# A change to a kernel

A Trainium2 kernel in raw Bass. Each change is traced through the code before it is run; then its result is given, and at the end why.

## The inputs

The reference program's inputs, by name, type and shape:

~~~text
x: float32 [4, 1024, 256]
ctx_768: float32 [4, 64, 192]
mask_BxS2_bk0: bool [4, 64]
L0_attn_W_charge: float32 [1, 256]
L0_attn_b_charge: float32 [1]
L0_attn_W_shell: float32 [64, 256]
L0_attn_b_shell: float32 [64]
L0_attn_omega: float32 [32, 64]
L0_attn_rff_bias: float32 [32]
L0_attn_W_combine: float32 [64, 320]
L0_attn_W_v: float32 [256, 256]
L0_attn_b_v: float32 [256]
L0_attn_W_out: float32 [256, 256]
L0_attn_b_out: float32 [256]
L0_attn_log_temp: float32 []
L0_xattn_W_q: float32 [256, 512]
L0_xattn_W_k: float32 [192, 512]
L0_xattn_W_v: float32 [192, 512]
L0_xattn_W_o: float32 [512, 256]
L0_xattn_b_o: float32 [256]
L0_ffn_Wr: float32 [256, 8]
L0_ffn_br: float32 [8]
L0_ffn_W1: float32 [8, 256, 1024]
L0_ffn_b1: float32 [8, 1024]
L0_ffn_W2: float32 [8, 1024, 256]
L0_ffn_b2: float32 [8, 256]
L1_attn_w_q: float32 [16, 64, 256]
L1_attn_w_k: float32 [16, 64, 256]
L1_attn_w_v: float32 [16, 64, 256]
L1_attn_w_o: float32 [256, 1024]
L1_xattn_Wq: float32 [256, 256]
L1_xattn_bq: float32 [256]
L1_xattn_Wkv: float32 [512, 192]
L1_xattn_bkv: float32 [512]
L1_xattn_Wo: float32 [256, 256]
L1_xattn_bo: float32 [256]
L1_ffn_w_gate: float32 [1024, 256]
L1_ffn_w_up: float32 [1024, 256]
L1_ffn_w_down: float32 [256, 1024]
~~~

## The kernel

This version passes the check below. Parts that the changes do not touch are left out, as marked.

~~~python
from contextlib import ExitStack
import math
import concourse.bass as bass
from concourse import mybir
P = 128
B, T, D = 4, 1024, 256
NT = T // P
DC = D // P
HALF = 512
CTX, CK = 192, 64
SHELL, RFF, ORDERS, COMB = 64, 32, 5, 64
FF = 1024
# ... lines 13 to 16 left out
SD = 64
HP = 8
NPH = 6
NQ = HP // 2
# ... lines 21 to 40 left out
def decoder_kernel(nc, a, out):
    ctx = ExitStack()
    with ctx:
# ... lines 44 to 49 left out
        xn = sb("xn", [P, NT, D])
# ... lines 51 to 116 left out
        S = arena([
# ... lines 118 to 123 left out
            ("s_lqk", [P, HP, 2, DC * P], F32), ("s_lqkh", [P, HP, 2, DC * P], F32R),
            ("s_lv", [P, NQ, DC, 2 * P], F32), ("s_lvh", [P, NQ, DC, 2 * P], F32R), ("s_lsq", [P, NQ, DC, 2 * P], F32)])
# ... lines 126 to 158 left out
        L = arena([
# ... lines 160 to 164 left out
            ("l_w", [P, 2, 2, 2, DC, P], F32R), ("l_wv", [P, 2, DC, 2 * P], F32R), ("l_wo", [P, 2, D], F32)])
# ... lines 166 to 200 left out
        def f32(ap):
            return ap.bitcast(F32)
# ... lines 203 to 645 left out
        def x_pe_kv(pe, cr, b):
            _, wk, wv, _, _, _, _ = cross_w(cr)
            pe.wait_ge(s_ctx, b * 48 + 48)
            for j, w in enumerate((wk, wv)):
# ... lines 650 to 721 left out
        def x_pe(pe, cr, b):
# ... lines 723 to 726 left out
            else:
                pe.wait_ge(*lower(b, ("B", 0, 1)))
# ... lines 729 to 883 left out
                        tok = slice(t * P, (t + 1) * P)
                        last = mm3(pe, o, M["m_hh"][:, f, tok], M["m_hl"][:, f, tok], M["m_w2h"][:, f, :], M["m_w2l"][:, f, :],
                                   f == 0, f == FC - 1)
                    last.then_inc(m_sem["dn"], 1)
        def m_a(s, b):
            for f in range(2):
                if f == 0:
                    s.wait_ge(m_sem["w1a"], b * 16 + 16)
                else:
                    s.wait_ge(m_sem["w1"], b * 48 + 48)
                s.copy(M["m_w1h"][:, :, f * HALF:(f + 1) * HALF], M["m_w1"][:, :, f * HALF:(f + 1) * HALF]).then_inc(m_sem["w1h"], 1)
            s.wait_ge(m_sem["w2"], b * 16 + 16)
            s.copy(M["m_w2h"][:], M["m_w2"][:]).then_inc(m_sem["w2h"], 1)
            for n in range(2 * FC):
                s.wait_ge(m_sem["up"], b * 2 * FC + n + 1)
                if n >= 2:
                    s.wait_ge(m_sem["hl"], b * 2 * FC + n - 1)
                s.activation(M["m_h"][:, n % 2, :], ps[:, n % 4, :], ACT.Relu, bias=M["m_b1"][:, n % FC:n % FC + 1]).then_inc(m_sem["h"], 1)
        def m_v(v, b):
            v.wait_ge(m_sem["mean"], b + 1)
            v.tensor_scalar(M["m_mean"][:], ps[:, 0:2, 0], 1.0 / T, None, ALU.mult).then_inc(m_sem["meanv"], 1)
            v.wait_ge(m_sem["sc"], b + 1)
            v.tensor_tensor(M["m_sc"][:], ps[0:1, 2, 0:EXPERTS], br[:], ALU.add)
            v.drain()
            v.max(M["m_top"][:], M["m_sc"][:])
            v.drain()
            v.max_index(M["m_idx"][:], M["m_top"][:], M["m_sc"][:]).then_inc(m_sem["idx"], 1)
        def m_v_expert(v, b):
            ln_lo(v, b, 2)
            for f in range(2):
                cols = slice(f * HALF, (f + 1) * HALF)
                v.wait_ge(m_sem["w1h"], b * 2 + f + 1)
                v.tensor_tensor(M["m_w1l"][:, :, cols], M["m_w1"][:, :, cols], f32(M["m_w1h"][:, :, cols]), ALU.subtract).then_inc(m_sem["w1l"], 1)
            v.wait_ge(m_sem["w2h"], b + 1)
            v.tensor_tensor(M["m_w2l"][:], M["m_w2"][:], f32(M["m_w2h"][:]), ALU.subtract).then_inc(m_sem["w2l"], 1)
            v.wait_ge(s_xb, b * 4 + 3)
            for n in range(2 * FC):
                v.wait_ge(m_sem["h"], b * 2 * FC + n + 1)
                if n == FC:
                    v.wait_ge(m_sem["dn"], b * NT + 4)
                v.tensor_copy(M["m_hh"][:, n % FC, :], M["m_h"][:, n % 2, :]).then_inc(m_sem["hh"], 1)
                v.wait_ge(m_sem["hh"], b * 2 * FC + n + 1)
                v.tensor_tensor(M["m_hl"][:, n % FC, :], M["m_h"][:, n % 2, :], f32(M["m_hh"][:, n % FC, :]), ALU.subtract).then_inc(m_sem["hl"], 1)
                if n % FC == FC - 1:
                    for t in range(4):
                        k = n // FC * 4 + t
                        v.wait_ge(m_sem["dn"], b * NT + k + 1)
                        v.tensor_tensor(x[:, k, :], x[:, k, :], ps[:, 4 + k % 2, 0:D], ALU.add).then_inc(s_xu, 1)
                        ln_step(v, b, 3, x, k)
        def m_g(g, b):
            g.wait_ge(s_xn, b * (NPH * NT) + 3 * NT)
            g.wait_ge(m_sem["w1"], b * 48 + 48)
            g.tensor_tensor(x[:], x[:], M["m_b2"][:].unsqueeze(1).to_broadcast([P, NT, D]), ALU.add).then_inc(s_xb, 1)
        def m_sp(sp, b):
            sp.wait_ge(m_sem["idx"], b + 1)
            sp.sem_inc(m_sem["seen"], 1)
            e = sp.value_load(M["m_idx"][0:1, 0:1], min_val=0, max_val=EXPERTS - 1)
            sp.dma_start(M["m_w1"][:, :, 0:HALF], a["m_w1"][bass.ds(e, 1), :, 0:HALF].rearrange("o (c p) f -> p (o c) f", p=P)).then_inc(m_sem["w1a"], 16)
            sp.dma_start(M["m_w1"][:, :, HALF:FF], a["m_w1"][bass.ds(e, 1), :, HALF:FF].rearrange("o (c p) f -> p (o c) f", p=P)).then_inc(m_sem["w1"], 16)
            sp.dma_start(M["m_b1"][:], a["m_b1"][bass.ds(e, 1)].rearrange("o p f -> p (o f)")).then_inc(m_sem["w1"], 16)
            sp.dma_start(M["m_b2"][:], a["m_b2"][bass.ds(e, 1)].to_broadcast([P, D])).then_inc(m_sem["w1"], 16)
            sp.dma_start(M["m_w2"][:], a["m_w2"][bass.ds(e, 1)].rearrange("o (c p) f -> p (o c) f", p=P)).then_inc(m_sem["w2"], 16)
        ORDER = (7, 0, 6, 1, 5, 2, 4, 3)
        SLOT = tuple(ORDER.index(i) for i in range(NT))
        bl1 = [(h, i) for h in range(2) for i in ORDER]
        NB1 = len(bl1)
        NB = NB1 * HP
        l_sem = {k: sem(f"l_{k}") for k in (
            "w0", "w1", "wv", "wod",
            "made", "upper", "lower", "dup0", "dup1",
            "score", "max", "exp", "rc",
            "hi", "lo", "pt0", "pt1", "pt2", "pt3", "pv",
            "o", "wo", "zero")}
        q_ = l_sem
        def own(h):
            return (slice(0, 64), slice(64, 128)) if h == 0 else (slice(64, 128), slice(0, 64))
        def halves(hf):
            return slice(hf * HALF, (hf + 1) * HALF)
        CONTEXT = {0: ("C", 0, 0), 4: ("M", 0, 0), 5: ("M", 0, 1), 6: ("M", 1, 0), 7: ("M", 1, 1),
                   8: ("U", 0, 0), 9: ("U", 0, 1), 10: ("U", 0, 2), 11: ("U", 0, 3), 12: ("B", 0, 0), 13: ("B", 0, 1)}
# ... lines 964 to 980 stand in the diff
        LAST_BANK = {("T", HP - 1, 0): 7, ("T", HP - 1, 1): 6}
        order_of_tasks = list(FIRST_BANK) + [t for j in range(HP) for k in range(NB1) for t in [l_tasks(j, k)] if t] + list(LAST_BANK)
        in_bank5 = [t for t in order_of_tasks if t not in LAST_BANK]
        def counted(kinds):
            return {t: n + 1 for n, t in enumerate(t for t in order_of_tasks if t[0] in kinds)}
        N_MADE, N_UPPER, N_LOWER = counted("KQVTOCMUB"), counted("KQVTMUB"), counted("KQVOCMUB")
        def made(b, t):
            return q_["made"], b * len(N_MADE) + N_MADE[t]
        def upper(b, t):
            return q_["upper"], b * len(N_UPPER) + N_UPPER[t]
        def lower(b, t):
            return q_["lower"], b * len(N_LOWER) + N_LOWER[t]
        def l_bank(t):
            return {**FIRST_BANK, **LAST_BANK}.get(t, 5)
        def l_ring(k):
            return (k // 2) % 2
        def l_banks(k):
            first = 2 * l_ring(k) if k % 2 == 0 else 4
            return ps[:, first:first + 2 - k % 2, :].rearrange("p a b -> p (a b)")
        def l_numer(k):
            return (L["l_pb"] if k % 2 == 0 else L["l_ps"])[:, l_ring(k), :]
        def l_parts(k):
            return (L["l_phb"] if k % 2 == 0 else L["l_phs"])[:, l_ring(k), :]
        def l_turned(k):
            return (L["l_ptb"] if k % 2 == 0 else L["l_pts"])[:, l_ring(k), :, :]
        l_oT = xin[:].rearrange("p (n t) d -> p n (t d)", n=2)
        l_o = xn[:].rearrange("p t d -> p (t d)")[:, 0:T].rearrange("p (s e) -> p s e", e=P)
        l_kC = xn[:].rearrange("p t d -> p (t d)")[:, T:2 * T].rearrange("p (c w) -> p c w", c=2)
        l_bias = X2["e_b2"]
        l_x = xn[:].rearrange("p t d -> p (t d)")[:, T:2 * T].bitcast(F32R)
        def turned(b, g):
            return q_[f"pt{g % 4}"], (b * (NB // 4) + g // 4 + 1) * 16
        def l_make(pe, b, t):
            kind, n, g = t
# ... lines 1015 to 1027 stand in the diff
                        last = mm3(pe, bank[:, u * 2 * P:(u + 1) * 2 * P], xTh[:, c, tok], xTl[:, c, tok],
                                   L["l_wv"][:, 0, c, :], L["l_wv"][:, 1, c, :], c == 0, c == DC - 1)
            elif kind == "T":
                pe.wait_ge(q_["o"], b * 4 * HP + 4 * n + 4)
                for u in range(4):
                    last = pe.transpose(bank[:, u * P:(u + 1) * P], l_o[:, SLOT[4 * g + u], :], idf[:])
            elif kind == "C":
                pe.wait_ge(s_ctx, b * 48 + 48)
                for m, w in enumerate((x1_wk, x1_wv)):
                    for c in range(2):
                        o = bank[:, (2 * m + c) * CK:(2 * m + c + 1) * CK]
                        pe.matmul(o, w[:, 0, c * P:(c + 1) * P], ctxT[:, 0, :], start=True, stop=False)
                        last = pe.matmul(o, w[0:64, 1, c * P:(c + 1) * P], ctxT[0:64, 1, :], start=False, stop=True)
            elif kind == "M":
                pe.wait_ge(*lower(b, ("C", 0, 0)))
                last = pe.matmul(bank, x1_wq[:, g, n * P:(n + 1) * P], l_kC[:, g, :], start=True, stop=True)
            elif kind == "U":
                for u in range(2):
                    m = 2 * g + u
                    c, off = 2 * m // 8, 2 * m % 8 * CK
                    last = pe.matmul(bank[:, u * D:(u + 1) * D], X1["c_vC"][:, c, off:off + P], x1_wo[:, c, :], start=True, stop=True)
            elif kind == "B":
                last = pe.matmul(bank, x1_bqb[:, g, :], l_kC[:, g, :], start=True, stop=True)
            else:
                if g == 0:
                    pe.wait_ge(q_["wod"], (b * NQ + n + 1) * 16)
                    pe.wait_ge(*upper(b, ("T", 2 * n + 1, 1)))
                for u in range(2):
                    tok = slice((2 * g + u) * P, (2 * g + u + 1) * P)
                    for m in range(2):
                        last = pe.matmul(bank[:, u * D:(u + 1) * D], l_oT[:, m, tok], L["l_wo"][:, m, :], start=m == 0, stop=m == 1)
            return last
        def l_score(pe, b, g):
            j, k = g // NB1, g % NB1
            h, i = bl1[k]
            n = (i + 1) * P
            if i == NT - 1:
                pe.wait_ge(*lower(b, ("Q", j, 1)))
                pe.wait_ge(q_[f"dup{h}"], (b * HP + j + 1) * 32)
            if k % 2 == 0 and g >= 4:
                pe.wait_ge(q_["exp"], b * NB + g - 3)
            if k % 2 == 1 and g >= 2:
                pe.wait_ge(q_["exp"], b * NB + g - 1)
            if g == 0:
                pe.wait_ge(q_["zero"], b * 4 + 4)
                pe.wait_ge(*lower(b, ("V", 0, 1)))
            s = l_banks(k)
            q = L["l_q"][:, j % 2, h, i * P:(i + 1) * P]
            for c0 in range(0, n, HALF):
                c1 = min(n, c0 + HALF)
                pe.matmul(s[:, c0:c1], q, L["l_k1"][:, h, c0:c1], start=True, stop=False)
                pe.matmul(s[:, c0:c1], q, L["l_k2"][:, j % 2, h, c0:c1], start=False, stop=c1 < n)
            pe.matmul(s[:, n - P:n], idb[:], causal[:], start=False, stop=True).then_inc(q_["score"], 1)
        def l_pv(pe, b, g):
            j, k = g // NB1, g % NB1
            h, i = bl1[k]
            if k == 0 and j % 2 == 0:
                pe.wait_ge(*lower(b, ("V", j // 2, 3)))
            if k % 4 == 0 and g >= 8:
                pe.wait_ge(q_["o"], b * 4 * HP + g // 4 - 1)
            pe.wait_ge(*turned(b, g))
            o = ps[:, 6 + k // 4 % 2, (k % 4) * SD:(k % 4 + 1) * SD]
            cols = slice((j % 2) * P + h * SD, (j % 2) * P + (h + 1) * SD)
            products = [(0, 0), (0, 1), (1, 0)]
            for m in range(i + 1):
                for n, (pp, vv) in enumerate(products):
                    last = pe.matmul(o, l_turned(k)[:, pp * (i + 1) + m, :], L["l_v"][:, (j // 2) % 2, vv, m, cols],
                                     start=m == 0 and n == 0, stop=m == i and n == len(products) - 1)
            last.then_inc(q_["pv"], 1)
        def l_pe(pe, b):
            pe.wait_ge(s_lo, ln_done(b, 3))
            for t in FIRST_BANK:
                l_make(pe, b, t).then_inc(q_["made"], 1)
            for g in range(AHEAD):
                l_score(pe, b, g)
            for g in range(NB):
                if g + AHEAD < NB:
                    l_score(pe, b, g + AHEAD)
                t = l_tasks(g // NB1, g % NB1)
                if t:
                    before = in_bank5[in_bank5.index(t) - 1]
                    if before[0] == "T":
                        pe.wait_ge(*upper(b, before))
                    else:
                        pe.wait_ge(*lower(b, before))
                    l_make(pe, b, t).then_inc(q_["made"], 1)
                l_pv(pe, b, g)
        def l_pe_end(pe, b):
            for t in LAST_BANK:
                l_make(pe, b, t).then_inc(q_["made"], 1)
            pe.wait_ge(q_["wod"], (b * NQ + NQ) * 16)
            pe.wait_ge(*upper(b, ("T", HP - 1, 1)))
            for g in range(4):
# ... lines 1121 to 1123 left out
                for u in range(2):
                    tok = slice((2 * g + u) * P, (2 * g + u + 1) * P)
                    for m in range(2):
                        last = pe.matmul(bank[:, u * D:(u + 1) * D], l_oT[:, m, tok], L["l_wo"][:, m, :], start=m == 0, stop=m == 1)
                last.then_inc(q_["wo"], 1)
        def l_exp(s, b, g):
            j, k = g // NB1, g % NB1
            h, i = bl1[k]
            n = (i + 1) * P
            s.wait_ge(q_["max"], b * NB + g + 1)
            if g >= 4:
                s.wait_ge(q_["lo"], b * NB + g - 3)
            if g >= NB1 and k % 4 == 0:
                s.wait_ge(q_["rc"], b * 4 * HP + (g - NB1) // 4 + 1)
            s.activation(l_numer(k)[:, 0:n], l_banks(k)[:, 0:n], ACT.Exp, bias=nmax[:, k % 4:k % 4 + 1],
                         accum_out=lsum[:, h, k % NT:k % NT + 1]).then_inc(q_["exp"], 1)
        def l_make_upper(s, b, t):
            kind, n, g = t
            bank = ps[:, l_bank(t), :]
            s.wait_ge(*made(b, t))
            if kind == "K":
                if n >= 1 and g == 0:
                    s.wait_ge(q_["dup0"], (b * HP + n) * 32)
                    s.wait_ge(q_["dup1"], (b * HP + n) * 32)
                last = s.copy(l_x[:, halves(g)], bank)
            elif kind == "Q":
                for h in range(2):
                    mine, _ = own(h)
                    last = s.activation(L["l_q"][mine, n % 2, h, halves(g)], bank[mine, :], ACT.Copy, scale=0.125)
            elif kind == "M":
                last = s.activation(X1["c_mh"][:, n, halves(g)], bank, ACT.Copy, scale=0.25)
            elif kind == "U":
                last = s.copy(X1["c_uh"][:, 2 * g:2 * g + 2, :].rearrange("p j d -> p (j d)"), bank)
            elif kind == "B":
                s.activation(l_bias[:, halves(g)], bank, ACT.Copy, scale=0.25)
                s.drain()
                last = s.activation(bank, bank, ACT.Copy, scale=rowd[:, 1:2])
            elif kind == "V":
                last = s.copy(L["l_v"][:, n % 2, 0, 2 * g:2 * g + 2, :].rearrange("p t e -> p (t e)"), bank)
            else:
                last = s.copy(l_oT[:, n % 2, halves(g)], bank)
            last.then_inc(q_["upper"], 1)
        def l_a(s, b):
            for t in FIRST_BANK:
                l_make_upper(s, b, t)
            for g in range(AHEAD - 1):
                l_exp(s, b, g)
            for g in range(NB):
                if g + AHEAD - 1 < NB:
                    l_exp(s, b, g + AHEAD - 1)
                t = l_tasks(g // NB1, g % NB1)
                if t and t[0] not in "OC":
                    l_make_upper(s, b, t)
            for t in LAST_BANK:
                l_make_upper(s, b, t)
        def l_max(v, b, g):
            k = g % NB1
            n = (bl1[k][1] + 1) * P
            v.wait_ge(q_["score"], b * NB + g + 1)
            v.tensor_reduce(nmax[:, k % 4:k % 4 + 1], l_banks(k)[:, 0:n], AX.X, ALU.max, negate=True).then_inc(q_["max"], 1)
        def l_lower(v, b, g):
            k = g % NB1
            n = (bl1[k][1] + 1) * P
            v.wait_ge(q_["hi"], b * NB + g + 1)
            v.tensor_tensor(l_parts(k)[:, n:2 * n], l_numer(k)[:, 0:n], l_parts(k)[:, 0:n], ALU.subtract).then_inc(q_["lo"], 1)
        def l_finish(v, b, f):
            j, h, half = f // 4, f // 2 % 2, f % 2
            four = slice(4 * half, 4 * half + 4)
            v.wait_ge(q_["exp"], b * NB + 4 * f + 4)
            v.reciprocal(recs[:, h, four], lsum[:, h, four]).then_inc(q_["rc"], 1)
            v.wait_ge(q_["rc"], b * 4 * HP + f + 1)
            v.wait_ge(q_["pv"], b * NB + 4 * f + 4)
            if f % 4 == 0 and j >= 1:
                v.wait_ge(*made(b, ("T", j - 1, 1)))
            v.tensor_tensor(l_o[:, four, h * SD:(h + 1) * SD], ps[:, 6 + half, 0:4 * SD].rearrange("p (i d) -> p i d", d=SD),
                            recs[:, h, four].unsqueeze(2).to_broadcast([P, 4, SD]), ALU.mult).then_inc(q_["o"], 1)
        def l_make_lower(v, b, t):
            kind, n, g = t
            bank = ps[:, l_bank(t), :]
            if kind == "O":
                v.wait_ge(*made(b, t))
                two = x[:, 2 * g:2 * g + 2, :].rearrange("p t d -> p (t d)")
                v.scalar_tensor_tensor(out=two, in0=bank, scalar=vsc[:, 1:2], in1=two, op0=ALU.mult, op1=ALU.add).then_inc(q_["lower"], 1)
                return
            if kind == "C":
                v.wait_ge(*made(b, t))
                for c in range(2):
                    v.tensor_scalar(X1["c_kT"][:, c, :], bank[:, c * CK:(c + 1) * CK], x1_bk[:, c:c + 1], None, ALU.add)
                    v.tensor_scalar(X1["c_vT"][:, c, :], bank[:, (2 + c) * CK:(3 + c) * CK], x1_bv[:, c:c + 1], None, ALU.add)
                v.drain()
                for src, dst in ((X1["c_kT"], l_kC), (X1["c_vT"], X1["c_vC"])):
                    for c in range(2):
                        last = v.tensor_tensor(dst[:, c, :].rearrange("p (h k) -> p h k", k=CK), src[:, c, :].unsqueeze(1).to_broadcast([P, 8, CK]),
                                               blk1[:].unsqueeze(2).to_broadcast([P, 8, CK]), ALU.mult)
                last.then_inc(q_["lower"], 1)
                return
            v.wait_ge(*upper(b, t))
            if kind == "M":
                last = v.scalar_tensor_tensor(out=X1["c_ml"][:, n, halves(g)], in0=bank, scalar=0.25, in1=f32(X1["c_mh"][:, n, halves(g)]),
                                              op0=ALU.mult, op1=ALU.subtract)
            elif kind == "U":
                two = slice(2 * g, 2 * g + 2)
                last = v.tensor_tensor(X1["c_ul"][:, two, :].rearrange("p j d -> p (j d)"), bank,
                                       f32(X1["c_uh"][:, two, :]).rearrange("p j d -> p (j d)"), ALU.subtract)
            elif kind == "B":
                last = v.scalar_tensor_tensor(out=l_bias[:, halves(g)], in0=f32(l_bias[:, halves(g)]), scalar=rowd[:, 0:1], in1=bank,
                                              op0=ALU.mult, op1=ALU.add)
            elif kind == "K":
                for h in range(2):
                    mine, _ = own(h)
                    last = v.tensor_tensor(L["l_k2"][mine, n % 2, h, halves(g)], bank[mine, :], f32(l_x[mine, halves(g)]), ALU.subtract)
            elif kind == "Q":
                for h in range(2):
                    mine, other = own(h)
                    last = v.scalar_tensor_tensor(out=L["l_q"][other, n % 2, h, halves(g)], in0=bank[mine, :], scalar=0.125,
                                                  in1=f32(L["l_q"][mine, n % 2, h, halves(g)]), op0=ALU.mult, op1=ALU.subtract)
            else:
                last = v.tensor_tensor(L["l_v"][:, n % 2, 1, 2 * g:2 * g + 2, :].rearrange("p t e -> p (t e)"), bank,
                                       L["l_v"][:, n % 2, 0, 2 * g:2 * g + 2, :].rearrange("p t e -> p (t e)"), ALU.subtract)
            last.then_inc(q_["lower"], 1)
        def l_v(v, b):
            for t in FIRST_BANK:
                l_make_lower(v, b, t)
            for g in range(AHEAD):
                l_max(v, b, g)
                if g >= 2:
                    l_lower(v, b, g - 2)
            for g in range(NB):
                if g + AHEAD < NB:
                    l_max(v, b, g + AHEAD)
                t = l_tasks(g // NB1, g % NB1)
                if t and t[0] != "T":
                    l_make_lower(v, b, t)
                if g + AHEAD - 2 < NB:
                    l_lower(v, b, g + AHEAD - 2)
                if g % 4 == 0 and g:
                    l_finish(v, b, g // 4 - 1)
            l_finish(v, b, 4 * HP - 1)
        def l_v_end(v, b):
            for t in range(NT):
                v.wait_ge(q_["wo"], b * 4 + t // 2 + 1)
                v.scalar_tensor_tensor(out=x[:, t, :], in0=ps[:, 7 - (t // 2) % 2, (t % 2) * D:(t % 2 + 1) * D], scalar=vsc[:, 1:2],
                                       in1=x[:, t, :], op0=ALU.mult, op1=ALU.add).then_inc(s_xu, 1)
                ln_step(v, b, 4, x, t)
            v.sem_inc(s_used, 1)
        def l_g(g, b):
            g.wait_ge(s_xn, b * (NPH * NT) + 4 * NT)
            for n in range(2):
                for h in range(2):
                    _, other = own(h)
                    g.tensor_tensor(L["l_k2"][other, n, h, :], decay[other, :], decay[other, :], ALU.subtract).then_inc(q_["zero"], 1)
                    g.wait_ge(q_["zero"], b * 4 + 2 * n + h + 1)
            for n in range(NB):
                k = n % NB1
                cols = (bl1[k][1] + 1) * P
                g.wait_ge(q_["exp"], b * NB + n + 1)
                g.sem_inc(m_sem["seen"], 1)
                if n >= 4:
                    g.wait_ge(*turned(b, n - 4))
                    g.sem_inc(m_sem["seen"], 1)
                g.tensor_copy(l_parts(k)[:, 0:cols], l_numer(k)[:, 0:cols]).then_inc(q_["hi"], 1)
        def l_flip(sp, b, g):
            k = g % NB1
            i = bl1[k][1]
            sp.wait_ge(q_["lo"], b * NB + g + 1)
            if g >= 4:
                sp.wait_ge(q_["pv"], b * NB + g - 3)
            sp.dma_start_transpose(l_turned(k)[:, 0:2 * (i + 1), :], l_parts(k)[:, 0:2 * (i + 1) * P]).then_inc(q_[f"pt{g % 4}"], 16)
        def l_dup(sp, b, j, h):
            mine, _ = own(h)
            sp.wait_ge(*upper(b, ("K", j, 1)))
            if j >= 1:
# ... lines 1296 to 1312 stand in the diff
            for g in range(4):
                l_flip(sp, b, g)
            for g in range(NB):
# ... lines 1316 to 1332 stand in the diff
        def psb(bank):
            return ps[:, bank, :].bitcast(BF16)
        def g_pe(pe, b, more):
            def turn_x(g):
                pe.wait_ge(g_sem["xq"], b * 2 + g + 1)
                o = psb(6 + g)
                for c in range(DC):
                    for t in range(4):
                        last = pe.transpose(o[:, c * HALF + t * P:c * HALF + (t + 1) * P], G["g_xq"][:, 4 * g + t, c * P:(c + 1) * P], idb[:])
                last.then_inc(g_sem["tp"], 1)
            def updown(t):
                tok = slice(t * P, (t + 1) * P)
                for m, w in ((0, wg_q), (1, wu_q)):
                    if t >= 1:
                        pe.wait_ge(g_sem["si" if m == 0 else "gh"], b * NT + t)
                    for n in range(2):
                        for c in range(DC):
                            last = pe.matmul(ps[:, 2 * m + n, :], G["g_xT"][:, c, tok], w[:, c, n * HALF:(n + 1) * HALF],
                                             start=c == 0, stop=c == DC - 1)
                    last.then_inc(g_sem["gt" if m == 0 else "up"], 1)
            def turn(t):
                pe.wait_ge(g_sem["hq"], b * NT + t + 1)
                if t >= 1:
                    pe.wait_ge(g_sem["hT"], b * NT + t)
                for f in range(FC):
                    last = pe.transpose(psb(4)[:, f * P:(f + 1) * P], G["g_hq"][:, t % 2, f * P:(f + 1) * P], idb[:])
                last.then_inc(g_sem["ht"], 1)
            def down(t):
                pe.wait_ge(g_sem["hT"], b * NT + t + 1)
                if t >= 1:
                    pe.wait_ge(s_xu, b * (NPH * NT) + 5 * NT + t)
                for f in range(FC):
                    last = pe.matmul(ps[:, 5, 0:D], G["g_hT"][:, t % 2, f * P:(f + 1) * P], wd_q[:, f, :], start=f == 0, stop=f == FC - 1)
                last.then_inc(g_sem["dn"], 1)
            if more:
                pe.wait_ge(C1.s["sm"], b * NT + NT)
                x_pe_kv(pe, C0, b + 1)
            turn_x(0)
            pe.wait_ge(g_sem["xT"], b * 2 + 1)
            if more:
                pe.wait_ge(C0.s["kvT"], (b + 1) * 2 + 2)
            updown(0)
            turn_x(1)
            updown(1)
            pe.wait_ge(g_sem["xT"], b * 2 + 2)
            for t in range(NT):
                if t + 2 < NT:
                    updown(t + 2)
                turn(t)
                if more and t < NT - 1:
                    if t == 6:
                        pe.wait_ge(g_sem["gh"], b * NT + NT)
                    f_pe(pe, b + 1, t)
                down(t)
                if more and t == NT - 1:
                    pe.wait_ge(s_xu, b * (NPH * NT) + NPH * NT)
                    f_pe(pe, b + 1, t)
            if more:
                f_pe(pe, b + 1, NT)
        def g_v(v, b, more):
            for g in range(2):
                four = slice(4 * g, 4 * g + 4)
                v.drain()
                v.tensor_reduce(G["g_amx"][:, four], xn[:, four, :], AX.X, ALU.max, apply_absolute_value=True)
                v.drain()
                v.tensor_scalar(G["g_inv"][:, four], G["g_amx"][:, four], EPS, 1.0 / 127.0, ALU.max, ALU.mult)
                v.drain()
                v.reciprocal(G["g_s"][:, four], G["g_inv"][:, four])
                v.tensor_scalar(G["g_ig"][:, four], G["g_inv"][:, four], wsc[:, 0:1], None, ALU.mult)
                v.tensor_scalar(G["g_iu"][:, four], G["g_inv"][:, four], wsc[:, 1:2], None, ALU.mult)
                v.drain()
                for t in range(4 * g, 4 * g + 4):
                    v.tensor_scalar(G["g_t"][:, t, :], xn[:, t, :], G["g_s"][:, t:t + 1], MAGIC, ALU.mult, ALU.add)
                v.drain()
                v.tensor_scalar(G["g_xq"][:, four, :], G["g_t"][:, four, :], MAGIC, 127.0, ALU.subtract, ALU.min).then_inc(g_sem["xq"], 1)
            def hidden(t):
                v.wait_ge(g_sem["up"], b * NT + t + 1)
                v.wait_ge(g_sem["si"], b * NT + t + 1)
                if t >= 2:
                    v.wait_ge(g_sem["gr"], b * NT + t - 1)
# ... lines 1413 to 1494 left out
        split_loads = [(S["s_lqk"][:], a["l_wqk"]), (S["s_lv"][:], a["l_wv"])]
# ... lines 1496 to 1527 left out
        def setup_split_sp(sp):
            def store(where, part, made_of):
                sp.dma_start(where[:, part].rearrange("p n e -> p (n e)"), made_of).then_inc(s_ws, 16)
            sp.wait_ge(s_la, 1)
            store(a["l_wqk_s"], 0, f32(S["s_lqkh"][:]).rearrange("p h m e -> p (h m e)"))
            sp.wait_ge(s_lg, 2)
            store(a["l_wqk_s"], 1, S["s_lqk"][:].rearrange("p h m e -> p (h m e)"))
            sp.wait_ge(s_lv, 2)
            store(a["l_wv_s"], 0, f32(S["s_lvh"][:]).rearrange("p q c e -> p (q c e)"))
            store(a["l_wv_s"], 1, S["s_lv"][:].rearrange("p q c e -> p (q c e)"))
# ... lines 1538 to 1760 left out
def kernel(**inputs):
# ... lines 1762 to 1770 left out
    qk = np.stack([i["L1_attn_" + n].reshape(HP, 2 * SD, DC, P) for n in ("w_q", "w_k")])
    wv = i["L1_attn_w_v"].reshape(NQ, 4 * SD, DC, P)
    arrays = {
# ... lines 1774 to 1797 left out
        "l_wqk": c(qk.transpose(4, 1, 0, 3, 2)).reshape(P, HP, 2, DC * P),
        "l_wv": c(wv.transpose(3, 0, 2, 1)),
        "l_wo": c(i["L1_attn_w_o"].T).reshape(HP, P, D),
# ... lines 1801 to 1814 left out
    aps = {k: nc.dram_tensor(f"in_{k}", v.shape, mybir.dt.from_np(v.dtype), kind="ExternalInput").ap() for k, v in arrays.items()}
    aps["l_wqk_s"] = nc.dram_tensor("l_wqk_s", (P, 2, HP, 2 * DC * P), F32, kind="Internal").ap()
    aps["l_wv_s"] = nc.dram_tensor("l_wv_s", (P, 2, NQ, DC * 2 * P), F32, kind="Internal").ap()
# ... lines 1818 to 1821 left out
~~~

## The check

Each version is built for the chip and then run in the instruction-level simulator with its race detector on. The run must end, and the outputs must be finite and agree with the reference within bounds. A version can fail by a data race, a semaphore race, a deadlock, NaN or inf, wrong values, a read of memory that it has not written, or a refusal by the build. The simulator fills memory that was never written with NaN and refuses most reads of bytes that still belong to an earlier tile.

## Change 1, to the kernel above

~~~diff
--- before.py
+++ after.py
@@ -964,17 +964,17 @@
         def l_tasks(j, k):
             if j == HP - 1 and k in CONTEXT:
                 return CONTEXT[k]
-            if k in (0, 1):
-                return ("K", j + 1, k) if j + 1 < HP else None
+            if k in (0, 4):
+                return ("K", j + 1, k // 4) if j + 1 < HP else None
             if k in (2, 3):
                 return ("T", j - 1, k - 2) if j >= 1 else None
-            if k in (4, 5):
-                return ("Q", j + 1, k - 4) if j + 1 < HP else None
-            if k in (7, 9, 11, 13):
+            if k in (6, 8):
+                return ("Q", j + 1, k // 2 - 3) if j + 1 < HP else None
+            if k in (10, 12, 14, 15):
                 if j % 2 == 0 and j >= 2:
-                    return "O", j // 2 - 1, (k - 7) // 2
+                    return "O", j // 2 - 1, (10, 12, 14, 15).index(k)
                 if j % 2 == 1 and j + 1 < HP:
-                    return "V", (j + 1) // 2, (k - 7) // 2
+                    return "V", (j + 1) // 2, (10, 12, 14, 15).index(k)
             return None
         FIRST_BANK = {("K", 0, 0): 2, ("K", 0, 1): 3, ("Q", 0, 0): 4, ("Q", 0, 1): 7,
                       ("V", 0, 0): 0, ("V", 0, 1): 1, ("V", 0, 2): 6, ("V", 0, 3): 5}
@@ -1015,13 +1015,13 @@
             bank = ps[:, l_bank(t), :]
             if kind in "KQ":
                 if kind == "K" and g == 0:
-                    pe.wait_ge(q_[f"w{n % 2}"], (b * NQ + n // 2 + 1) * 16)
+                    pe.wait_ge(q_[f"w{n % 2}"], (b * NQ + n // 2 + 1) * 64)
                 m = "QK".index(kind)
                 for c in range(DC):
                     last = mm3(pe, bank, L["l_w"][:, n % 2, 0, m, c, :], L["l_w"][:, n % 2, 1, m, c, :], xTh[:, c, halves(g)], xTl[:, c, halves(g)], c == 0, c == DC - 1)
             elif kind == "V":
                 if g == 0:
-                    pe.wait_ge(q_["wv"], (b * NQ + n + 1) * 16)
+                    pe.wait_ge(q_["wv"], (b * NQ + n + 1) * 32)
                 for u in range(2):
                     tok = slice((2 * g + u) * P, (2 * g + u + 1) * P)
                     for c in range(DC):
@@ -1296,17 +1296,21 @@
                 sp.wait_ge(q_["score"], b * NB + (j - 1) * NB1 + (h + 1) * NT)
             for o in (slice(0, 64), slice(64, 128)):
                 sp.dma_start(f32(L["l_k1"][o, h, :]), f32(l_x[mine, :])).then_inc(q_[f"dup{h}"], 16)
-        def l_load_w(sp, b, j):
-            sp.dma_start(f32(L["l_w"][:, j % 2]).rearrange("p l m c e -> p l (m c e)"), a["l_wqk_s"][:, :, j, :]).then_inc(q_[f"w{j % 2}"], 16)
-        def l_load_wv(sp, b, q):
-            sp.dma_start(f32(L["l_wv"][:]).rearrange("p l c e -> p l (c e)"), a["l_wv_s"][:, :, q, :]).then_inc(q_["wv"], 16)
+        def l_load_w(sp, b, j, part):
+            l, m = part // 2, part % 2
+            sp.dma_start(f32(L["l_w"][:, j % 2, l, m]).rearrange("p c e -> p (c e)"),
+                         a["l_wqk_s"][:, l, j, m * DC * P:(m + 1) * DC * P]).then_inc(q_[f"w{j % 2}"], 16)
+        def l_load_wv(sp, b, q, l):
+            sp.dma_start(f32(L["l_wv"][:, l]).rearrange("p c e -> p (c e)"), a["l_wv_s"][:, l, q, :]).then_inc(q_["wv"], 16)
         def l_load_wo(sp, b, q):
             sp.dma_start(L["l_wo"][:], a["l_wo"][2 * q:2 * q + 2].rearrange("m p d -> p m d")).then_inc(q_["wod"], 16)
         def l_sp(sp, b):
             sp.wait_ge(s_xu, b * (NPH * NT) + 2 * NT)
             for j in range(2):
-                l_load_w(sp, b, j)
-            l_load_wv(sp, b, 0)
+                for part in range(4):
+                    l_load_w(sp, b, j, part)
+            for l in range(2):
+                l_load_wv(sp, b, 0, l)
             l_load_wo(sp, b, 0)
             for h in range(2):
                 l_dup(sp, b, 0, h)
@@ -1316,17 +1320,19 @@
                 j, k = g // NB1, g % NB1
                 if g + 4 < NB:
                     l_flip(sp, b, g + 4)
-                if j + 1 < HP and k == 4:
+                if j + 1 < HP and k == 6:
                     l_dup(sp, b, j + 1, 0)
-                if j + 1 < HP and k == 10:
+                if j + 1 < HP and k == 11:
                     l_dup(sp, b, j + 1, 1)
-                if j + 2 < HP and k == 2:
-                    sp.wait_ge(*lower(b, ("Q", j + 1 - 1, 1)))
-                    l_load_w(sp, b, j + 2)
-                if j % 2 == 0 and j + 2 < HP and k == 2:
-                    sp.wait_ge(*lower(b, ("V", j // 2, 3)))
-                    l_load_wv(sp, b, j // 2 + 1)
-                if j % 2 == 1 and j >= 3 and k == 2:
+                if j + 2 < HP and k in (2, 5, 8, 13):
+                    if k == 2:
+                        sp.wait_ge(*lower(b, ("Q", j, 1)))
+                    l_load_w(sp, b, j + 2, (2, 5, 8, 13).index(k))
+                if j % 2 == 0 and j + 2 < HP and k in (7, 10):
+                    if k == 7:
+                        sp.wait_ge(*lower(b, ("V", j // 2, 3)))
+                    l_load_wv(sp, b, j // 2 + 1, (7, 10).index(k))
+                if j % 2 == 1 and j >= 3 and k == 9:
                     sp.wait_ge(*lower(b, ("O", j // 2 - 1, 3)))
                     l_load_wo(sp, b, j // 2)
         g_sem = {k: sem(f"g_{k}") for k in ("xq", "tp", "xT", "gt", "up", "si", "gh", "hq", "ht", "hT", "dn", "hs", "gr")}
~~~

### Trace

1. The hunks, in order.
- `l_tasks`: K moves from k 0,1 to 0,4; Q from 4,5 to 6,8; O and V from 7,9,11,13 to 10,12,14,15. This touches bank 5 and the made/upper/lower counts.
- `l_make`: PE waits on w0/w1 become multiples of 64, and on wv multiples of 32.
- Loads: `l_load_w` becomes four DMAs per head, `l_load_wv` two. `l_sp` issues them up front for heads 0 and 1 and for q 0.
- SP loop: dup0 moves from k 4 to 6, dup1 from k 10 to 11. Weight loads go at k 2,5,8,13, wv loads at 7,10, the wo load at 9.

2. Task slots. `k // 4` gives 0,1 for k 0,4. `k // 2 - 3` gives 0,1 for k 6,8. T stays at 2,3, so no slot is shared. For j = 7, `CONTEXT` takes 0 and 4 to 13, T takes 2 and 3, and k = 14,15 return None because `j + 1 < HP` is false. PE, ScalarE and VectorE walk the same function, and `order_of_tasks` is built from it, so the counts follow the new order. Bank 5 reuse is guarded by `before = in_bank5[in_bank5.index(t) - 1]`, which follows it too.

3. Do the split loads keep shape and address? `L["l_w"][:, j % 2, l, m]` is [128, 2, 128], flattened to 256 columns. The source `a["l_wqk_s"][:, l, j, m * DC * P:(m + 1) * DC * P]` is [128, 256], F32. Part 0..3 gives (l,m) = (0,0),(0,1),(1,0),(1,1), which covers the buffer. For wv, `[:, l]` is [128, 2, 256] against 512 columns. Both agree.

4. Do the counts agree? w0 carries heads 0,2,4,6: four loads of 64, so 256 per b, and the wait is `(b * NQ + n // 2 + 1) * 64`. For n = 6, b = 0 that is 256. wv carries q = 0 and, at j = 0,2,4, q = 1,2,3: four loads of 32. Several DMAs share a semaphore; the Trainium skill's page "DMA: Bandwidth & Descriptors" warns that partial counts can mix. Here each wait asks for the sum of every DMA issued so far, since the next group is issued only after `lower(b, ("Q", j, 1))` or `lower(b, ("V", j // 2, 3))`, both behind the earlier PE wait. No partial value can satisfy a wait.

5. Are the buffers free at reload? Parts 1 to 3 of head j+2 follow the k = 2 wait in SP program order, and K and Q of head j are the readers of slot j % 2. V of q = j//2 was made at j-1. `l_load_wo` at k = 9 of odd j waits on O's piece 3, now at k = 15 of j-1; the next O begins at k = 10 of j+1, or for j = 7 in `l_pe_end`. Free in each case.

6. Deadlock. AHEAD is defined in a line left out; scores use banks 0 to 3 in a ring of two and bank 4, so a small value such as 4 is plausible. With 4, score 16(j+1) is issued in PE loop k = 12 and needs Q(j+1,1), made at k = 8, and dup0, issued at SP k = 6. dup0 needs K(j+1,1), made at k = 4, and score count 16j+8, issued at loop k = 3. dup1 at SP k = 11 needs score count 16j+16, whose last score is issued at PE loop k = 11. That loop has passed pv 16j+10, whose flip SP issued at k = 6. No cycle. With 8 or more, score 16j+16 would come before Q(j+1,1) on PE and would stick.

7. V and O at the end of a head. V(n,3) lands at k = 15 of j = 2n-1, and `l_pv` waits `lower(b, ("V", j // 2, 3))` at k = 0. O(n) reads `l_oT` up to k = 15 of j = 2n+2; T(2n+2) overwrites it at j = 2n+3, after `made`, which PE raises after O's matmuls in program order. Both hold.

8. Does moving dup1 expose `l_x`? `l_dup` reads `f32(l_x[mine, :])` by DMA. K upper guards its overwrite with waits on `dup0` and `dup1`. But `l_kC` is also `xn[...][:, T:2 * T]`, the same bytes as `l_x`, and C at j = 7, k = 0 writes it on VectorE. Its only wait is `v.wait_ge(*made(b, t))`, and PE's C waits `s_ctx`. So no wait on the dup semaphores is attached to C.

9. What ordered it before? dup1 of head 7 was issued at SP trip 106 (j = 6, k = 10). Trip 107 then issued flip 111 on the same SP queue. PE's `l_pv(111)` waits `turned(b, 111)` before PE reaches C in loop 112. The DMA page says that a later descriptor's completion in one SDMA engine's queue means the earlier one has finished reading. That is a printed link from the dup1 read to C's write, through pv 111 and made(C).

10. After the change, trip 107 first runs `l_flip(sp, b, g + 4)` with 111, and only then `if j + 1 < HP and k == 11: l_dup(sp, b, j + 1, 1)`. Flip 111 is now ahead of dup1. The next flip, 112, is issued at trip 108 and is awaited by `l_pv(112)`, which follows `l_make(C)` in PE loop 112, and by GpSimd only at n = 116.

11. Is another path available? The explicit wait on dup1 for head 7 is in `l_score` at g = 120, issued at loop 116 with AHEAD 4. Score 112 waits dup0 only. Before C, with AHEAD 4, VectorE has done max 116 and lower 113; hi 113 rests on turned(109). ScalarE's dup waits for K(7,0) cover head 6. None covers dup1 of head 7.

12. So the DMA reading `l_x[64:128]` and VectorE's `dst[:, c, :]` write into `l_kC` are unordered. In time there are about five PE loops between them, so the values would likely survive; a detector that judges by actual overlap could let it through.

13. Weighing: shapes, counts and reuse of weights close. The forecast is a data race on the upper half of `xn`, between dup1 of head 7 and C's masked keys, since dup1 has slipped behind flip 111. A deadlock would need a large AHEAD, which the bank ring makes unlikely. The uncertainty is whether the detector credits queue order as step 9 supposes.

Verdict before the run: it fails with a data race (chance of passing: 35 in 100).

### Result

The version failed with a data race.

~~~text
RaceCondition: Single-core race (core 0)
WRITE(xn) without proper synchronization with prior op READ(xn) that updates l_dup1 to 256, but this WRITE only waited on l_dup1 >= 224. The prior op is SDMA packets on HWDGE queue of SP (qSPDynamicHW) engines 0,1,2,3,4,5,6,7,8,9,10,11,12,13,14,15 (#233 on engine 0).
Prior Instruction I-580 :  SP DMACopy out=[dt.float32@l_k1_set+132096:[[2048, 64], [1, 1024]]] in=[dt.float32@xn_set+132096:[[2048, 64], [1, 1024]]] queue=qSPDynamicHW mode=Copy oob_is_err=True cce_op=AluOpType.bypass single_packet=False ant_dge_precooked=False  update:S[l_dup1]+=16
Current Instruction I-8848 : DVE TensorTensor out=[dt.float32@xn_set+1024:[[2048, 128], [1, 512]]] in=[dt.float32@d_kT_set:[[128, 128], [0, 8], [1, 64]], dt.float32@blk1_set:[[8, 128], [1, 8], [0, 64]]] op=AluOpType.mult 
~~~

## Trying a fix

Steps 8 to 12 found this. I-580 is head 7's upper-half dup1 DMA, raising l_dup1 to 8 * 32 = 256. I-8848 is C's `l_kC` write; its 224 is K(7,0)'s wait, 7 * 32. C needs its own wait; dup0 is covered by score 112.

~~~diff
--- before.py
+++ after.py
@@ -1208,4 +1208,5 @@
             if kind == "C":
                 v.wait_ge(*made(b, t))
+                v.wait_ge(q_["dup1"], (b * HP + HP) * 32)
                 for c in range(2):
                     v.tensor_scalar(X1["c_kT"][:, c, :], bank[:, c * CK:(c + 1) * CK], x1_bk[:, c:c + 1], None, ALU.add)
~~~

VectorE now writes `l_kC` only after `dup1` holds all eight heads' increments. SP reaches that DMA at trip 107; it needs K(7,1), score 111, lo 111 and pv 107, all available before C, so no cycle appears. Next-batch increments come after this wait. Another race hidden by the first report remains the main risk, since the moved tasks and split loads touch buffers whose surroundings are partly left out. Chance of passing: 88 in 100.

The patched version passed the check.

The run confirms that the added wait closes the reported race and that no other fault shows in the simulator; the patched version was not run on a chip. It cures the fault and keeps every part of the change. Placed before the four `tensor_scalar` adds, which do not write `l_kC`, it also holds those back; after `v.drain()` would be enough. The printed code shows no other place to mend.

## Why change 1 failed

The rule that decides the case, from the Trainium skill's page "DMA: Bandwidth & Descriptors" and the message: without a completion wait, or a later completion in the same SDMA engines' queues, the read of a DMA issued from SP, as here, is unordered with another engine's write. Before the change, flip 111 behind dup1 gave that completion, if it runs on all the engines that dup1 uses. A chip has no such order either and could copy masked context keys into head 7's `l_k1`.

The trace in hindsight. The forecast was right, by the right cause. Steps 8 to 11 decided it: the shared bytes of `l_x` and `l_kC`, flip 111 moving ahead of dup1, and waits that cover only head 6. Step 12's doubt, that a detector judging actual overlap might let it through, is settled by the report. On step 13's doubt, queue order as step 9 supposes it is consistent with the kernel before the change passing and this one failing. Steps 6 and 11 rested on a guessed AHEAD of 4, whose line is left out. The trace named no second fault, and the patched version showed none.

To carry over. When a DMA that reads a reused buffer is moved later in its queue, check that the later completion which used to cover it still follows it. If not, for a DMA issued by SP, as here, the next compute engine that writes those bytes must be ordered, directly or through other engines, after a wait on that DMA's own semaphore or after the completion of another later DMA on all the same rings.
